# A change to a kernel

A Trainium2 kernel in raw Bass. Each change is traced through the code before it is run; then its result is given, and at the end why.

## The inputs

From the reference program:

~~~python
kernel_name = 'mk_xattn_ffn_d2_seqx_r8_3bed34'
~~~

The reference program's inputs, by name, type and shape:

~~~text
x: float32 [8, 256, 128]
ctx_1024: float32 [8, 256, 128]
L0_xattn_w_out: float32 [128, 128]
L0_xattn_b_out: float32 [128]
L0_ffn_Wr: float32 [128, 8]
L0_ffn_W1: float32 [8, 128, 512]
L0_ffn_W2: float32 [8, 512, 128]
L1_xattn_W_Q: float32 [128, 128]
L1_xattn_b_Q: float32 [128]
L1_xattn_W_K: float32 [128, 128]
L1_xattn_b_K: float32 [128]
L1_xattn_W_V: float32 [128, 128]
L1_xattn_b_V: float32 [128]
L1_xattn_W_O: float32 [128, 128]
L1_xattn_b_O: float32 [128]
L1_ffn_w_gate: float32 [384, 128]
L1_ffn_w_up: float32 [384, 128]
L1_ffn_w_down: float32 [128, 384]
~~~

## The kernel

This version passes the check below. Parts that the changes do not touch are left out, as marked.

~~~python
from contextlib import ExitStack
import concourse.bass as bass
from concourse import mybir
ALU = mybir.AluOpType
ACT = mybir.ActivationFunctionType
AX = mybir.AxisListType
F32 = mybir.dt.float32
BF16 = mybir.dt.bfloat16
I32 = mybir.dt.int32
I16 = mybir.dt.int16
U16 = mybir.dt.uint16
P = 128
B, S, D = 8, 256, 128
H, DK = 16, 8
NT = B * S // P
TPB = S // P
PAIRS = H // 2
QUADS = H // 4
E8 = 8
HID = 512
HC = HID // P
REG = B * S + P
MT = NT + E8 - 1
FF = 384
FC = FF // P
BLK = 32
EPS = 1e-5
ACT_QMAX = 2.0 ** 15 - 1.0
W_QMAX = 2.0 ** 3 - 1.0
TINY = 1e-12
Q_SLOT = (0, 0, 0, 1, 1, 2)
K_SLOT = (0, 1, 2, 0, 1, 0)
SLOTS = len(Q_SLOT)
SROW = 2 * DK
SROWS = SLOTS * SROW
MROW = P - 2 * 3
RING = 4
ISQ = float(DK) ** -0.5
MAGIC = 1.5 * 2.0 ** 23
NB = FC * B * S // 512
def emit(nc, A, out):
    ctx = ExitStack()
    with ctx:
        def sb(name, shape, dt=F32):
            return ctx.enter_context(nc.sbuf_tensor(name, shape, dt))
        sems = {}
        def sm(name, i=""):
            key = f"{name}_{i}"
            if key not in sems:
                sems[key] = ctx.enter_context(nc.semaphore(key))
            return sems[key]
        PER_LAYER = dict(ln_step=15 * (B + 6), st_done=8 * B, exp_done=8 * B, a_done=16 * B, red_done=16 * B, pv_done=4 * B,
                         parts_ready=B, q_evac=2 * B, mt_evac=B, mt_done=B, mx_ready=B, v_ready=B, xn_ready=B, bias_added=B,
                         xn2_ready=B, t_done=B, ot_evac=B, ont_done=B, ont_evac=B, ott_done=B, norm_done=B,
                         y_done=B, x_done=B,
                         q_loaded=16 * SLOTS * (B // RING), m_loaded=16 * (B // 2))
        def upto(name, L, n, i=""):
            return sm(name, i), n + L * PER_LAYER[name]
        T, V, G, C = nc.tensor, nc.vector, nc.gpsimd, nc.scalar
        ident = sb("ident", [P, P])
        identb = sb("identb", [P, P], BF16)
        ones = sb("ones", [P, P], BF16)
        before = sb("before", [P, P], BF16)
        x = sb("x", [P, NT, D])
        xn = sb("xn", [P, NT, D])
        ctxt = sb("ctxt", [P, NT, D])
        v1 = sb("v1", [P, NT, D])
        kstack = sb("kstack", [P, RING, 2, PAIRS, S], BF16)
        qstack = sb("qstack", [P, RING, PAIRS, S], BF16)
        qparts = sb("qparts", [P, 2, 3, S], BF16)
        qf = sb("qf", [P, 2, S])
        qr = sb("qr", [P, S])
        xnt = sb("xnt", [P, S])
        ex = sb("ex", [P, 4, 2, TPB, S])
        vpad = sb("vpad", [P, 2, TPB, H, 32])
        mx = sb("mx", [P, 2, TPB, 2, PAIRS])
        mr = sb("mr", [P, TPB, 2, PAIRS])
        mparts = sb("mparts", [P, TPB, 2, 3, PAIRS], BF16)
# ... lines 79 to 128 left out
        zt = sb("zt", [P, D])
        hg = sb("hg", [P, 2, HID])
        w3 = sb("w3", [P, 3 * FF])
        w3t = sb("w3t", [P, 3 * FF])
        w3i = sb("w3i", [P, 3 * FF], I16)
        wam = sb("wam", [P, 3 * FF // BLK])
        wrs = sb("wrs", [P, 3 * FF // BLK])
        sc = sb("sc", [P, 26])
        spare = sb("spare", [P, 1])
        am = sb("am", [P, 5, NB])
        ex_flat = ex[:, :, :, :, :].rearrange("p a b c d -> p (a b c d)")
        neg = ex_flat[0:3 * RING, 0:PAIRS * S // 2].bitcast(BF16)
        kst_f = kstack[:, :, :, :, :].rearrange("p a b c d -> p (a b c d)").bitcast(F32)
        qst_f = qstack[:, :, :, :].rearrange("p a b c -> p (a b c)").bitcast(F32)
        kd = [nc.dram_tensor(f"kd{i}", (SROWS, PAIRS, B * S), BF16, kind="Internal").ap() for i in range(2)]
        xs_d = nc.dram_tensor("xs_d", (E8 * REG + P, D), F32, kind="Internal").ap()
        ys_d = nc.dram_tensor("ys_d", (MT * P, D), F32, kind="Internal").ap()
        ps = [ctx.enter_context(nc.psum_tensor(f"ps{i}", [P, 512], F32)) for i in range(8)]
        st_bank = [[ps[0], ps[1]], [ps[2], ps[3]]]
        a_bank = [ps[4], ps[5]]
        o_bank, misc = ps[6], ps[7]
        x_v = A["x"].rearrange("b (t p) d -> p (b t) d", p=P)
        c_v = A["ctx_1024"].rearrange("b (t p) d -> p (b t) d", p=P)
        chains = {}
        def link(eng, ins, name):
            chains[name] = chains.get(name, 0) + 1
            ins.then_inc(sm(name), 1)
            eng.wait_ge(sm(name), chains[name])
        def perm(ap):
            return ap.rearrange("a (p r d) -> a d r p", r=2, d=DK)
        def as_perm(ap):
            return ap.rearrange("a (d r p) -> a d r p", r=2, d=DK)
        def flat(ap):
            return ap.rearrange("p a b -> p (a b)")
        def keys0_pe(pe):
            pe.wait_ge(sm("ident"), 1)
            keys0_chunks_pe(pe, (0, 1))
        def keys0_chunks_pe(pe, chunks):
            for c in chunks:
                pe.wait_ge(sm("cperm"), 4 * c + 4)
                for t in range(4):
                    last = T.transpose(ps[c][:, P * t:P * t + P], xn[:, 4 * c + t, :], ident[:, :])
                last.then_inc(sm("p_k", 0), 1)
        def keys1_pe(pe):
            pe.wait_ge(*upto("exp_done", 0, 8 * B))
            for c in range(4):
                for t in range(4):
                    last = T.transpose(ps[c][:, P * t:P * t + P], ctxt[:, 4 * c + t, :], ident[:, :])
                last.then_inc(sm("p_ct"), 1)
            pe.wait_ge(sm("ld_w"), 16 * 12)
            for c in range(4):
                pe.wait_ge(sm("a_ct"), c + 1)
                T.matmul(ps[c][:, :], wk[:, :], ctx_t[:, 512 * c:512 * c + 512], start=True, stop=True).then_inc(sm("p_k", 1), 1)
        def keys1_act(act):
            for c in range(4):
                act.wait_ge(sm("p_ct"), c + 1)
                C.copy(ctx_t[:, 512 * c:512 * c + 512], ps[c][:, :]).then_inc(sm("a_ct"), 1)
            act.wait_ge(sm("ld_w"), 16 * 12)
            act.wait_ge(sm("kd_stored", 0), 16 * SLOTS)
            for c in range(4):
                act.wait_ge(sm("p_k", 1), c + 1)
                for dst in (kr[:, 512 * c:512 * c + 512], kp[:, 0, 512 * c:512 * c + 512]):
                    C.activation(dst, ps[c][:, :], ACT.Identity, bias=bqk[:, 1:2]).then_inc(sm("a_k", 1), 1)
        def keys0_dve(dve, c):
            L, col = 0, slice(512 * c, 512 * c + 512)
            dve.wait_ge(sm("a_k", L), c + 1)
            link(dve, V.tensor_tensor(kr[:, col], ps[c][:, :], kp[:, 0, col], ALU.subtract), "dve_chain")
            link(dve, V.tensor_copy(kp[:, 1, col], kr[:, col]), "dve_chain")
            V.tensor_tensor(kp[:, 2, col], kr[:, col], kp[:, 1, col], ALU.subtract).then_inc(sm("d_k", L), 1)
        def keys_sp(sp, L):
            for i in range(SLOTS):
                keys_slot_sp(sp, L, i, slice(2 * S if L == 0 else 0, B * S), "kd_stored")
        def keys_slot_sp(sp, L, i, tokens, done):
            chunks = tokens.stop // 512 if tokens.stop > 512 else 1
            sp.wait_ge(sm("a_k", L), chunks * (1 + L))
            sp.wait_ge(sm("d_k", L), chunks)
            sp.dma_start(kd[L][SROW * i:SROW * i + SROW, :, tokens].rearrange("q p t -> (q p) t"), kp[:, K_SLOT[i], tokens]).then_inc(sm(done, L), 16)
        def values1_pe(pe, c):
            pe.wait_ge(sm("a_k", 1), 2 * c + 2)
            for t in range(4):
                k = P * (4 * c + t)
                last = T.matmul(ps[c][:, P * t:P * t + P], ctx_t[:, k:k + P], wv[:, :], start=(t == 0), stop=(t == 3), skip_group_check=True)
            last.then_inc(sm("p_v1"), 1)
        def values1_dve(dve, c):
            dve.wait_ge(sm("p_v1"), c + 1)
            V.tensor_tensor(v1[:, 4 * c:4 * c + 4, :], ps[c][:, :].rearrange("p (t d) -> p t d", t=4),
                            bv[:, :].unsqueeze(1).to_broadcast([P, 4, D]), ALU.add).then_inc(sm("d_v1"), 1)
        def prologue_sp(sp):
            for i in range(4):
                sp.dma_start(ctxt[:, 4 * i:4 * i + 4, :], c_v[:, 4 * i:4 * i + 4, :]).then_inc(sm("ld_ctx", i), 16)
            sp.wait_ge(sm("neg"), 1)
            sp.wait_ge(sm("kzero"), 4)
            for r in range(2):
                k = MROW + 3 * r
                sp.dma_start(kstack[k:k + 3, :, r, :, :].rearrange("k a p t -> k a (p t)"), neg).then_inc(sm("neg_stored"), 16)
            sp.wait_ge(sm("qzero"), 2)
            for n in range(2):
                for i in range(SLOTS):
                    keys_slot_sp(sp, 0, i, slice(S * n, S * n + S), ("kd_first", "kd_second")[n])
        def first_keys_sp(sp):
            sp.wait_ge(sm("kd_first", 0), 16 * SLOTS)
            for r in range(2):
                sp.dma_start(kstack[r:SROWS:2, 0, r, :, :], kd[0][r:SROWS:2, :, 0:S]).then_inc(sm("k_first"), 16)
        def prologue_act(act):
            act.dma_start(x[:, 0:4, :], x_v[:, 0:4, :]).then_inc(sm("ld_x", 0), 16)
            act.dma_start(x[:, 4:16, :], x_v[:, 4:16, :]).then_inc(sm("ld_x", 1), 16)
            with nc.allow_non_contiguous_dma(reason="two vectors of 128 elements"):
                for i, n in enumerate(("b_q", "b_k")):
                    act.dma_start(bqk[:, i:i + 1], A[n].unsqueeze(1)).then_inc(sm("ld_w"), 16)
            for dst, n in ((wq, "w_q"), (wk, "w_k"), (wv, "L1_xattn_W_V"), (wo[0], "w_out_t"), (wo[1], "L1_xattn_W_O"), (wr, "L0_ffn_Wr")):
                act.dma_start(dst[:, :], A[n]).then_inc(sm("ld_w"), 16)
            for dst, n in ((bo[0], "L0_xattn_b_out"), (bo[1], "L1_xattn_b_O"), (bv, "L1_xattn_b_V")):
                act.dma_start(dst[:, :], A[n].partition_broadcast(P)).then_inc(sm("ld_w"), 16)
            act.dma_start(w3[:, 2 * FF:3 * FF], A["L1_ffn_w_down"]).then_inc(sm("ld_w"), 16)
            keys0_chunks_act(act, (0, 1))
        def keys0_chunks_act(act, chunks):
            for c in chunks:
                act.wait_ge(sm("p_k", 0), c + 1)
                C.copy(kp[:, 0, 512 * c:512 * c + 512], ps[c][:, :]).then_inc(sm("a_k", 0), 1)
        def prologue_pool(pool):
            G.memset(ident[:, :], 0.0).then_inc(sm("pool_chain"), 1)
# ... lines 250 to 267 left out
        def prologue_pool_late(pool):
            link(pool, G.memset(vpad[:, :, :, :, :], 0.0), "pool_chain")
            for q in range(QUADS):
                for o in ((9 * q + DK,) if q < 3 else (DK, 9 + DK, 18 + DK)):
                    last = G.memset(vpad[:, :, :, 4 * q:4 * q + 4, o:o + 1], 1.0)
            link(pool, last, "pool_chain")
        def prologue_dve(dve):
            V.memset(neg, -1.0).then_inc(sm("neg"), 1)
            for i in (0, 1):
                V.memset(kst_f[:, 2048 * i:2048 * i + 2048], 0.0).then_inc(sm("kzero"), 1)
            cperm_dve(dve, range(8))
        def cperm_dve(dve, tiles):
            for t in tiles:
                if t % 4 == 0:
                    dve.wait_ge(sm("ld_ctx", t // 4), 16)
                V.tensor_copy(as_perm(xn[:, t, :]), perm(ctxt[:, t, :])).then_inc(sm("cperm"), 1)
        first_b, last_b = -5, B + 5
        steps = [(b, s) for b in range(first_b, last_b) for s in range(8)]
        LNB = -4
        def ok(b):
            return 0 <= b < B
        def transposed_at(b, s):
            return b + 3 if s == (3 if b < 0 else 6) and ok(b + 3) else None
        def queries_at(b, s):
            return b + 3 if s == (3 if b < 0 else 7) and ok(b + 3) else None
        def parts_at(b, s):
            n = b + 3 if b < 0 else b + 2
            return n if s == (1 if b < -1 else 4 if b < 0 else 0) and ok(n) and (b < 0 or n >= 3) else None
        def scores_at(b, s):
            g = 8 * b + s + 12
            return g // 8, g % 8
        def ln_cols(b):
            return (0 if ok(b + 4) else 2), (4 if ok(b - 2) else 2)
        def attention_sp(sp, L):
            for b, s in steps:
                if L == 0 and (b, s) == (-3, 0):
                    first_keys_sp(sp)
                n = b + 3 if b < 0 else b + 2
                if s == 0 and ok(n) and (b < 0 or n >= 3) and (L == 1 or b >= -2):
                    if n >= RING:
                        sp.wait_ge(*upto("st_done", L, 8 * (n - RING) + 8))
                    if L == 1 and n == 0:
                        sp.wait_ge(*upto("st_done", 0, 8 * B))
                    if L == 1 or n > 0:
                        sp.wait_ge(sm("kd_second" if L == 0 and n == 1 else "kd_stored", L), 16 * SLOTS)
                        for r in range(2):
                            sp.dma_start(kstack[r:SROWS:2, n % RING, r, :, :], kd[L][r:SROWS:2, :, S * n:S * n + S]).then_inc(sm(f"k_loaded{L}", n % RING), 16)
                n = parts_at(b, s) if b != -1 else 2 if s == 7 else None
                if n is not None:
                    sp.wait_ge(*upto("parts_ready", L, n + 1))
                    for i, c in enumerate(Q_SLOT):
                        k = SROW * i
                        sp.dma_start(qstack[k:k + SROW, n % RING, :, :], qparts[:, n % 2, c, :]).then_inc(sm("q_loaded", n % RING), 16)
                if L == 0 and (b, s) == (-2, 2):
                    keys_sp(sp, 0)
                if L == 0 and s == 2 and ok(b):
                    sp.dma_start(w12[:, 2 * HID * b:2 * HID * b + HID], A["L0_ffn_W1"][b]).then_inc(sm("ld_e"), 16)
                    o = 2 * HID * b + HID
                    sp.dma_start(w12[:, o:o + HID].rearrange("p (c d) -> p c d", c=HC), A["L0_ffn_W2"][b].rearrange("(c p) d -> p c d", p=P)).then_inc(sm("ld_e"), 16)
                if L == 0 and (b, s) == (0, 3):
                    for i, n in enumerate(("L1_ffn_w_gate", "L1_ffn_w_up")):
                        sp.dma_start(w3[:, FF * i:FF * i + FF].rearrange("p (c h) -> p c h", c=FC), A[n].rearrange("(c p) h -> p c h", p=P)).then_inc(sm("ld_e"), 16)
                if s == 6 and ok(b + 1):
                    n = b + 1
                    sp.wait_ge(*upto("mt_evac", L, n + 1))
                    sp.dma_start(qstack[MROW:P, n % RING, :, :], mt[:, n % 2, :]).then_inc(sm("m_loaded", n % 2), 16)
        def attention_pool(pool, L):
            vsrc = ctxt if L == 0 else v1
            def pl(ins):
                link(pool, ins, "pool_chain")
            for b, s in steps:
                if s == 2 and ok(b + 3):
                    n = b + 3
                    k = (b - 1) % 2
                    if L == 0:
                        pool.wait_ge(sm("p_k", 0), (2 * n + 1) // 4 + 1)
                    pool.wait_ge(*upto("ln_step", L, 15 * (b - LNB)))
                    for i in range(2):
                        t = 2 * n + i
                        dst = xn[:, t, :]
                        last = G.tensor_scalar(as_perm(dst) if L == 0 else dst, perm(x[:, t, :]) if L == 0 else x[:, t, :],
                                               nw[:, k, 1, i:i + 1], nmr[:, k, i:i + 1], ALU.mult, ALU.add)
                    last.then_inc(sm("xn_ready"), 1)
# ... lines 351 to 357 left out
                if s == 3 and ok(b + 1):
                    n = b + 1
                    if n >= 2:
                        pool.wait_ge(*upto("pv_done", L, 4 * (n - 2) + 4))
                    elif L == 0:
                        pool.wait_ge(sm("ld_ctx", 0), 16)
                    else:
                        pool.wait_ge(*upto("pv_done", 0, 4 * B))
                        pool.wait_ge(sm("d_v1"), 4)
                    if L == 0 and n % 2 == 0:
                        pool.wait_ge(sm("ld_ctx", n // 2), 16)
# ... lines 369 to 373 left out
                if s == 4 and ok(b + 1):
                    n = b + 1
                    pool.wait_ge(*upto("red_done", L, 16 * n + 16))
                    if n >= 1:
                        pool.wait_ge(*upto("mt_done", L, n))
                    m_, r_ = mx[:, n % 2], mr[:, :, :, :]
                    pl(G.tensor_scalar(mparts[:, :, :, 0, :], m_, 1.0, None, ALU.mult))
                    pl(G.tensor_tensor(r_, m_, mparts[:, :, :, 0, :], ALU.subtract))
# ... lines 382 to 384 left out
                if n is not None and b >= 0:
# ... lines 386 to 388 left out
                    if n >= 2:
                        pool.wait_ge(*upto("q_loaded", L, 96 * ((n - 2) // RING + 1), (n - 2) % RING))
                    pl(G.tensor_tensor(qr[:, :], qf[:, n % 2, :], qparts[:, n % 2, 0, :], ALU.subtract))
                    pl(G.tensor_scalar(qparts[:, n % 2, 1, :], qr[:, :], 1.0, None, ALU.mult))
# ... lines 393 to 399 left out
                if L == 1 and s == 6 and b < B - 6:
                    for t in range(0 if b == first_b else 2 * b + 12, 2 * b + 14):
                        G.indirect_dma_start(out=ctxt[:, t, :], out_offset=None, in_=ys_d,
                                             in_offset=bass.IndirectOffsetOnAxis(ap=gslot[:, t:t + 1], axis=0)).then_inc(sm("gathered", t // 2), 16)
                if s == 7 and ok(b - 2):
                    n = b - 2
                    pool.wait_ge(*upto("ln_step", L, 15 * (b - LNB + 1)))
                    for i in range(2):
                        t = 2 * n + i
                        last = G.tensor_scalar(xn[:, t, :], x[:, t, :], nw[:, b % 2, 1, 2 + i:3 + i], nmr[:, b % 2, 2 + i:3 + i], ALU.mult, ALU.add)
                    last.then_inc(sm("xn2_ready"), 1)
                    pool.wait_ge(*upto("xn2_ready", L, n + 1))
                if L == 0 and s == 7 and ok(b - 4):
                    n = b - 4
                    t = slice(2 * n, 2 * n + 2)
                    pool.wait_ge(sm("pos_red"), n + 1)
                    pl(G.tensor_scalar(ebase[:, t], m1[:, t], -float(REG), float(E8 * REG), ALU.mult, ALU.add))
                    pl(G.tensor_tensor(ebase[:, t], posf[:, t], ebase[:, t], ALU.add))
                    pl(G.tensor_copy(slot[:, t], ebase[:, t]))
                    for k in (2 * n, 2 * n + 1):
                        G.indirect_dma_start(out=xs_d, out_offset=bass.IndirectOffsetOnAxis(ap=slot[:, k:k + 1], axis=0),
                                             in_=xn[:, k, :], in_offset=None).then_inc(sm("scattered"), 16)
        def attention_act(act, L):
            for b, s in steps:
                if ok(b):
                    n = 8 * b + s
                    act.wait_ge(*upto("st_done", L, n + 1))
                    if n >= 4:
                        act.wait_ge(*upto("pv_done", L, (n - 4) // 2 + 1))
                    for r in range(2):
                        last = C.activation(ex[:, n % 4, r, :, :], st_bank[n % 2][r][:, :].rearrange("p (k q) -> p k q", k=2), ACT.Exp, scale=ISQ)
                    last.then_inc(sm("exp_done"), 1)
                n = transposed_at(b, s)
                if n is not None:
                    act.wait_ge(*upto("t_done", L, n + 1))
                    if L == 0:
                        if n >= 2:
                            act.wait_ge(*upto("parts_ready", L, n - 1))
                            act.wait_ge(*upto("q_loaded", L, 96 * ((n - 2) // RING + 1), (n - 2) % RING))
                        C.copy(qf[:, n % 2, :], misc[:, 0:S]).then_inc(sm("q_evac"), 1)
                        C.copy(qparts[:, n % 2, 0, :], misc[:, 0:S]).then_inc(sm("q_evac"), 1)
                    else:
                        C.copy(xnt[:, :], misc[:, 0:S]).then_inc(sm("xnt_evac"), 1)
                n = queries_at(b, s)
                if L == 1 and n is not None:
                    act.wait_ge(sm("qp_done"), n + 1)
                    if n >= 2:
                        act.wait_ge(*upto("parts_ready", L, n - 1))
                        act.wait_ge(*upto("q_loaded", L, 96 * ((n - 2) // RING + 1), (n - 2) % RING))
                    C.activation(qf[:, n % 2, :], misc[:, 0:S], ACT.Identity, bias=bqk[:, 0:1]).then_inc(sm("q_evac"), 1)
                    C.activation(qparts[:, n % 2, 0, :], misc[:, 0:S], ACT.Identity, bias=bqk[:, 0:1]).then_inc(sm("q_evac"), 1)
# ... lines 451 to 459 left out
                if s == 1 and ok(b - 1):
                    act.wait_ge(*upto("pv_done", L, 4 * b))
                    if b >= 2:
                        act.wait_ge(*upto("ott_done", L, b - 1))
# ... lines 464 to 476 left out
        def ln_dve(dve, L, b, u):
            c0, c1 = ln_cols(b)
            c = slice(c0, c1)
            ve, y, a, hv = (nw[:, b % 2, i, c] for i in range(4))
            if u > 14:
                return
            if ln_steps[0]:
                dve.wait_ge(sm("ln_step"), ln_steps[0])
            ln_steps[0] += 1
            if u == 0:
                for i in range(c0, c1):
                    t = 2 * (b + 4) + i if i < 2 else 2 * (b - 2) + i - 2
                    if i == 0 and L == 0:
                        dve.wait_ge(sm("ld_x", 0 if b + 4 < 2 else 1), 16)
                    if i == 2:
                        dve.wait_ge(*upto("x_done", L, b - 1))
                    if i == 0 and L == 1:
                        dve.wait_ge(sm("combined"), b + 5)
                    last = V.bn_stats(stat[:, b % 2, i, :], x[:, t, :])
            elif u == 1:
                for i in range(c0, c1):
                    last = V.bn_aggr(mv[:, b % 2, i, :], stat[:, b % 2, i, :])
            elif u == 2:
                last = V.tensor_scalar(ve, mv[:, b % 2, c, 1], EPS, None, ALU.add)
            elif u == 3:
                V.tensor_scalar(hv, ve, -0.5, None, ALU.mult)
                last = V.tensor_scalar(a.bitcast(I32), ve.bitcast(I32), 1, None, ALU.logical_shift_right)
            elif u == 4:
                if ok(b + 2):
                    dve.wait_ge(*upto("xn_ready", L, b + 3))
                if ok(b - 4):
                    dve.wait_ge(*upto("xn2_ready", L, b - 3))
                last = V.tensor_scalar(y.bitcast(I32), a.bitcast(I32), -1.0, float(0x5F3759DF), ALU.mult, ALU.add)
            elif u < 14:
                if u % 3 == 2:
                    last = V.tensor_tensor(a, y, y, ALU.mult)
                elif u % 3 == 0:
                    last = V.tensor_tensor(a, a, hv, ALU.mult)
                else:
                    last = V.scalar_tensor_tensor(y, a, 1.5, y, ALU.add, ALU.mult)
            else:
                last = V.scalar_tensor_tensor(nmr[:, b % 2, c], mv[:, b % 2, c, 0], -1.0, y, ALU.mult, ALU.mult)
            last.then_inc(sm("ln_step"), 1)
        def attention_dve(dve, L):
            def dl(ins):
                link(dve, ins, "dve_chain")
            for b, s in steps:
                n, p = scores_at(b, s)
                if L == 1 and s == 7 and ok(b + 5):
                    m = b + 5
                    dve.wait_ge(sm("gathered", m), 32)
                    for t in (2 * m, 2 * m + 1):
                        last = V.scalar_tensor_tensor(x[:, t, :], ctxt[:, t, :], gate[:, t:t + 1], x[:, t, :], ALU.mult, ALU.add)
                    last.then_inc(sm("combined"), 1)
                for r in range(2):
                    if ok(n):
                        u = 16 * n + 2 * p + r
                        dve.wait_ge(*upto("a_done", L, u + 1))
                        if n >= 2:
                            dve.wait_ge(*upto("mx_ready", L, n - 1))
                        V.reduce_max(mx[:, n % 2, :, r, p], a_bank[r][:, :].rearrange("q (t k) -> q t k", t=2), AX.X).then_inc(sm("red_done"), 1)
                    if ok(b + 4) or ok(b - 2):
                        ln_dve(dve, L, b, 2 * s + r)
                n = parts_at(b, s)
                if n is not None and b < 0:
                    dve.wait_ge(*upto("q_evac", L, 2 * n + 2))
                    if n >= 2:
                        dve.wait_ge(*upto("q_loaded", L, 16 * SLOTS * ((n - 2) // RING + 1), (n - 2) % RING))
                    dl(V.tensor_tensor(qr[:, :], qf[:, n % 2, :], qparts[:, n % 2, 0, :], ALU.subtract))
                    dl(V.tensor_copy(qparts[:, n % 2, 1, :], qr[:, :]))
                    V.tensor_tensor(qparts[:, n % 2, 2, :], qr[:, :], qparts[:, n % 2, 1, :], ALU.subtract).then_inc(sm("parts_ready"), 1)
                if L == 0 and (b, s) == (-4, 7):
                    keys0_dve(dve, 0)
                if L == 0 and (b, s) == (-3, 5):
                    cperm_dve(dve, range(8, NT))
                if L == 0 and (b, s) in ((-3, 6), (-3, 7), (-2, 0)):
                    keys0_dve(dve, 8 * b + s + 24 - 5)
                if L == 0 and s == 1 and ok(b - 3):
                    m = b - 3
# ... lines 556 to 559 left out
                if L == 0 and s in (2, 3, 4) and ok(b - 3):
# ... lines 561 to 568 left out
                    elif s == 3:
                        dve.wait_ge(sm("pri"), m + 1)
                        V.reduce_max(m1[:, tt], tmp[:, tt, :], AX.X).then_inc(sm("first"), 1)
                    else:
                        dve.wait_ge(sm("first"), m + 1)
                        V.tensor_tensor(oh[:, tt, :], tmp[:, tt, :], m1[:, tt].unsqueeze(2).to_broadcast([P, 2, E8]), ALU.is_equal).then_inc(sm("oh_done"), 1)
# ... lines 575 to 581 left out
                if L == 0 and s == 0 and ok(b - 4):
                    m = b - 4
                    tt = slice(2 * m, 2 * m + 2)
                    dve.wait_ge(sm("pos_evac"), m + 1)
                    V.reduce_sum(posf[:, tt], tmp[:, tt, :], AX.X).then_inc(sm("pos_red"), 1)
                if L == 1 and s == 0 and ok(b - 3):
                    m = b - 3
                    dve.wait_ge(*upto("xn2_ready", 1, m + 1))
                    V.reduce_max(am[:, 4, m:m + 1], flat(xn[:, 2 * m:2 * m + 2, :]), AX.X, apply_absolute_value=True).then_inc(sm("x_amax"), 1)
                if s == 2 and ok(b - 1):
                    dve.wait_ge(*upto("ott_done", L, b))
# ... lines 593 to 601 left out
                                               rec[:, 8 * t + 4:8 * t + 8, 0].unsqueeze(2).to_broadcast([P, 4, DK]), ALU.mult)
                    last.then_inc(sm("norm_done"), 1)
                if s == 4 and ok(b - 1):
                    dve.wait_ge(*upto("y_done", L, b))
                    dve.wait_ge(*upto("bias_added", L, b))
                    xx = x[:, 2 * b - 2:2 * b, :]
                    V.tensor_tensor(xx, misc[:, 0:S].rearrange("p (t d) -> p t d", t=2), xx, ALU.add).then_inc(sm("x_done"), 1)
        def attention_pe(pe, L):
            free = []
            def take():
                for s_, v in free:
                    pe.wait_ge(s_, v)
                free.clear()
            for b, s in steps:
                if ok(b):
                    n = 8 * b + s
                    if s == 0:
                        pe.wait_ge(*upto("m_loaded", L, 16 * (b // 2 + 1), b % 2))
                    if n >= 2:
                        pe.wait_ge(*upto("exp_done", L, n - 1))
                    for r in range(2):
                        for t in range(TPB):
                            last = T.matmul(st_bank[n % 2][r][:, S * t:S * t + S], kstack[:, b % RING, r, s, P * t:P * t + P],
                                            qstack[:, b % RING, s, :], start=(t == 0), stop=(t == 1), skip_group_check=True)
                    last.then_inc(sm("st_done"), 1)
                n, p = scores_at(b, s)
                if ok(n):
                    if p == 0:
                        pe.wait_ge(*upto("q_loaded", L, 96 * (n // RING + 1), n % RING))
                        if L == 0 and n == 0:
                            pe.wait_ge(sm("k_first"), 32)
                        elif L == 0:
                            pe.wait_ge(sm(f"k_loaded{L}", n % RING), 32 * (n // RING + (n % RING > 0)))
                        else:
                            pe.wait_ge(sm(f"k_loaded{L}", n % RING), 32 * (n // RING + 1))
                    for r in range(2):
                        u = 16 * n + 2 * p + r
                        if u >= 2:
                            pe.wait_ge(*upto("red_done", L, u - 1))
                        for t in range(TPB):
                            last = T.matmul(a_bank[r][:, S * t:S * t + S], qstack[0:MROW, n % RING, p, P * t:P * t + P],
                                            kstack[0:MROW, n % RING, r, p, :], start=(t == 0), stop=(t == 1), skip_group_check=True)
                        last.then_inc(sm("a_done"), 1)
                if s == 1 and ok(b - 1) or s in (3, 5, 7) and ok(b):
                    n, q = (b - 1, 3) if s == 1 else (b, (s - 3) // 2)
                    pe.wait_ge(*upto("exp_done", L, 8 * n + 2 * q + 2))
                    if q == 0:
                        pe.wait_ge(*upto("v_ready", L, n + 1))
                        if n >= 1:
                            pe.wait_ge(*upto("ot_evac", L, n))
                    for t in range(TPB):
                        for j in range(4):
                            h = 4 * q + j
                            last = T.matmul(o_bank[32 * j:32 * j + 32, S * (q // 3):S * (q // 3) + S], vpad[:, n % 2, t, h, :],
                                            ex[:, (8 * n + 2 * q + j // 2) % 4, j % 2, t, :],
                                            start=(q in (0, 3) and t == 0), stop=(q in (2, 3) and t == 1), skip_group_check=True)
                    last.then_inc(sm("pv_done"), 1)
                if L == 0 and s == 0 and ok(b - 3):
                    n = b - 3
                    pe.wait_ge(*upto("xn2_ready", 0, n + 1))
                    take()
                    for t in range(TPB):
                        last = T.transpose(misc[:, P * t:P * t + P], xn[:, 2 * n + t, :], ident[:, :])
                    last.then_inc(sm("t2_done"), 1)
# ... lines 666 to 734 left out
        def wbuf(i):
            return ex_flat[:, 2 * HID * (i % 4):2 * HID * (i % 4) + 2 * HID]
# ... lines 737 to 758 left out
        def experts_pool(pool):
            for c in range(4):
                col = slice(512 * c, 512 * c + 512)
                pool.wait_ge(sm("a_k", 1), 2 * c + 2)
                link(pool, G.tensor_tensor(kr[:, col], kr[:, col], kp[:, 0, col], ALU.subtract), "pool_chain")
                link(pool, G.tensor_copy(kp[:, 1, col], kr[:, col]), "pool_chain")
                G.tensor_tensor(kp[:, 2, col], kr[:, col], kp[:, 1, col], ALU.subtract).then_inc(sm("d_k", 1), 1)
            pool.wait_ge(sm("y_stored", 0), 16 * ((MT + 1) // 2))
            pool.wait_ge(sm("y_stored", 1), 16 * (MT // 2))
            pool.wait_ge(sm("tab_ready"), 1)
        def experts_act(act):
            act.wait_ge(sm("gdiff"), 1)
            C.activation(gate[:, :], gate[:, :], ACT.Exp).then_inc(sm("gexp"), 1)
            C.activation(spare[:, :], bqk[:, 0:1], ACT.Gelu)
            act.wait_ge(sm("consts"), 7)
# ... lines 774 to 778 left out
            for i in range(-1, MT):
# ... lines 780 to 790 left out
                if i == 16:
                    for k in range(3):
                        act.wait_ge(sm("wt_done"), k + 1)
                        C.copy(w3t[:, FF * k:FF * k + FF], ps[k][:, 0:FF]).then_inc(sm("wt_evac"), 1)
        def tables_dve(dve):
            def dl(ins):
                link(dve, ins, "dve_chain")
# ... lines 798 to 805 left out
            dl(V.tensor_tensor(cmp_[:, :, :], incl[:, :].unsqueeze(1).to_broadcast([P, MT, E8]), tidx[:, :].unsqueeze(2).to_broadcast([P, MT, E8]), ALU.is_le))
            V.reduce_sum(texpf[:, :], cmp_[:, :, :], AX.X).then_inc(sm("texpf"), 1)
            dve.wait_ge(sm("texpf"), 1)
            dl(V.tensor_tensor(cmp_[:, :, :], cmp_[:, :, :], ntile[:, :].unsqueeze(1).to_broadcast([P, MT, E8]), ALU.mult))
# ... lines 810 to 821 left out
        def experts_dve(dve):
            def dl(ins):
                link(dve, ins, "dve_chain")
# ... lines 825 to 828 left out
            dve.wait_ge(sm("ld_e"), 16 * (2 * E8 + 2))
            dve.wait_ge(*upto("pv_done", 0, 4 * B))
            for i in range(MT + 2):
                if i < MT:
# ... lines 833 to 856 left out
        def experts_pe(pe):
            keys1_pe(pe)
            pe.wait_ge(*upto("red_done", 0, 16 * B))
            pe.wait_ge(*upto("ot_evac", 0, B))
            for i in range(-1, MT + 1):
# ... lines 862 to 887 left out
                if i == 15:
                    pe.wait_ge(sm("wq_done"), 1)
                    pe.wait_ge(sm("d_v1"), 3)
                    for k in range(3):
                        for c in range(FC):
# ... lines 893 to 900 left out
        def gb(i):
            return kst_f[:, 512 * i:512 * i + 512]
        def ub(i):
            return u_blocks[i]
        def gib(i):
            return gi[:, 512 * i:512 * i + 512]
        def uib(i):
            return ui[:, 512 * i:512 * i + 512]
        def col(i):
            return sc[:, i:i + 1]
        def ff_sp(sp):
            o_v = out.rearrange("b (t p) d -> p (b t) d", p=P)
            for c in range(4):
                sp.wait_ge(sm("out_ready"), c + 1)
                sp.dma_start(o_v[:, 4 * c:4 * c + 4, :], x[:, 4 * c:4 * c + 4, :]).then_inc(sm("stored"), 16)
            sp.wait_ge(sm("stored"), 64)
        def ff_pool(pool):
            def gmax(k):
                pool.wait_ge(sm("max_own"), k + 1)
                G.partition_all_reduce(col(k + 8), col(k), P, bass.bass_isa.ReduceOp.max).then_inc(sm("max_all"), 1)
            gmax(0)
            gmax(1)
            gmax(2)
            gmax(3)
            gmax(4)
        def ff_act(act):
            C.activation(spare[:, :], bqk[:, 0:1], ACT.Sigmoid)
            for c in range(4):
                act.wait_ge(sm("xt_done"), c + 1)
                C.activation(xit[:, 512 * c:512 * c + 512], ps[4 + c][:, :], ACT.Copy, bias=-MAGIC).then_inc(sm("xt_evac"), 1)
            def evac(i):
                act.wait_ge(sm("gu_done"), i + 1)
                C.copy(gb(i) if i < NB else ub(i - NB), ps[i % 4][:, :]).then_inc(sm("gu_evac"), 1)
            for i in range(NB + 2):
                evac(i)
            act.wait_ge(sm("scales"), 1)
            for i in range(NB + 2):
                if i < NB:
                    C.activation(gib(i), gb(i), ACT.Copy, scale=col(17)).then_inc(sm("gi_done"), 1)
                if 1 <= i <= NB:
                    act.wait_ge(sm("gi_done"), i)
                    if i >= 5:
                        act.wait_ge(sm("sq_done"), (i - 5) // 2 + 1 if i % 2 else (i - 4) // 2)
                        act.wait_ge(sm("sq_act"), (i - 4) // 2)
                    C.activation(sig[(i - 1) % 4], gib(i - 1), ACT.Sigmoid, scale=col(16)).then_inc(sm("sg_done"), 1)
                if i >= 2 and i % 2:
                    act.wait_ge(sm("sg_done"), i - 1)
                    if i >= 6:
                        act.wait_ge(sm("p_done"), i - 5)
                    C.activation(sq[(i - 2) % 4], sig[(i - 2) % 4], ACT.Copy, scale=65536.0).then_inc(sm("sq_act"), 1)
                if i < 5:
                    evac(NB + 2 + 2 * i)
# ... lines 953 to 957 left out
            for i in range(NB):
                C.activation(gib(i), gb(i), ACT.Copy, scale=col(21)).then_inc(sm("ai_done"), 1)
                if 5 + i < NB:
                    up_int(act, 5 + i)
# ... lines 962 to 964 left out
        def up_int(act, i):
            if i == 0:
                act.wait_ge(sm("scales"), 2)
            C.activation(uib(i), ub(i), ACT.Copy, scale=col(19)).then_inc(sm("ui_done"), 1)
        def ff_dve(dve):
            def dl(ins):
                link(dve, ins, "dve_chain")
            def scale_of(m, true, dst, n):
                dl(V.tensor_tensor(col(m), col(m), col(true), ALU.mult))
                dl(V.tensor_scalar(col(dst), col(m), 1.0 / ACT_QMAX, TINY, ALU.mult, ALU.max))
                dl(V.reciprocal(col(dst + 1), col(dst)))
                V.tensor_tensor(col(dst + 1), col(dst + 1), col(true), ALU.mult).then_inc(sm("scales"), 1)
                dve.wait_ge(sm("scales"), n)
            dve.wait_ge(sm("x_amax"), B)
            V.reduce_max(col(0), am[:, 4, 0:B], AX.X).then_inc(sm("max_own"), 1)
            dve.wait_ge(sm("max_all"), 1)
            dl(V.tensor_scalar(col(14), col(8), 1.0 / ACT_QMAX, TINY, ALU.mult, ALU.max))
# ... lines 982 to 984 left out
            def amax(k, i, src):
                return V.reduce_max(am[:, k, i:i + 1], src, AX.X, apply_absolute_value=True)
# ... lines 987 to 989 left out
            dl(last)
            V.reduce_max(col(1), am[:, 0, 0:NB], AX.X).then_inc(sm("max_own"), 1)
            for i in range(2):
                dve.wait_ge(sm("gu_evac"), NB + i + 1)
# ... lines 994 to 996 left out
            def product(i):
                if i % 2:
                    dve.wait_ge(sm("sq_act"), i // 2 + 1)
                else:
                    dve.wait_ge(sm("sq_done"), i // 2 + 1)
                V.tensor_tensor(gb(i), gib(i), sq[i % 4], ALU.mult).then_inc(sm("p_done"), 1)
            for i in range(NB):
# ... lines 1004 to 1007 left out
                if i == 5:
                    dl(last)
                    V.reduce_max(col(2), am[:, 1, 0:NB], AX.X).then_inc(sm("max_own"), 1)
                if i == 7:
                    dve.wait_ge(sm("max_all"), 3)
# ... lines 1013 to 1026 left out
            dl(V.tensor_scalar(col(24), col(16), 1.0 / 65536.0, None, ALU.mult))
            V.reduce_max(col(3), am[:, 2, 0:NB], AX.X).then_inc(sm("max_own"), 1)
            dve.wait_ge(sm("max_all"), 4)
            scale_of(11, 24, 20, 3)
# ... lines 1031 to 1034 left out
                if i >= 1:
                    dve.wait_ge(sm("au_done"), i)
                    amax(3, i - 1, ub(i - 1))
            dve.wait_ge(sm("au_done"), NB)
            dl(amax(3, NB - 1, ub(NB - 1)))
            dl(V.tensor_tensor(col(25), col(20), col(18), ALU.mult))
            V.reduce_max(col(4), am[:, 3, 0:NB], AX.X).then_inc(sm("max_own"), 1)
            dve.wait_ge(sm("max_all"), 5)
            scale_of(12, 25, 22, 4)
            for i in range(NB):
                V.tensor_scalar(gb(i), ub(i), col(23), MAGIC, ALU.mult, ALU.add).then_inc(sm("o_magic"), 1)
            for c in range(4):
                down_dve(dve, c)
        def down_dve(dve, c):
            dve.wait_ge(sm("d_done"), c + 1)
            V.scalar_tensor_tensor(x[:, 4 * c:4 * c + 4, :], ps[4 + c][:, :].rearrange("p (t d) -> p t d", t=4), col(22),
                                   x[:, 4 * c:4 * c + 4, :], ALU.mult, ALU.add).then_inc(sm("out_ready"), 1)
        def ff_pe(pe):
            pe.wait_ge(*upto("exp_done", 1, 8 * B))
            pe.wait_ge(*upto("red_done", 1, 16 * B))
            pe.wait_ge(*upto("ot_evac", 1, B))
            for c in range(4):
                pe.wait_ge(sm("xq_done"), c + 1)
                for t in range(4):
                    last = T.transpose(ps[4 + c][:, P * t:P * t + P], xn[:, 4 * c + t, :], ident[:, :])
                last.then_inc(sm("xt_done"), 1)
            pe.wait_ge(sm("wt_evac"), 3)
            for i in range(2 * NB):
                k, j = i // NB, i % NB
                n, c = j // FC, j % FC
                pe.wait_ge(sm("xt_evac"), n + 1 if i < NB else 4)
                if i >= 4:
                    pe.wait_ge(sm("gu_evac"), i - 3)
                T.matmul(ps[i % 4][:, :], w3t[:, FF * k + P * c:FF * k + P * c + P], xit[:, 512 * n:512 * n + 512], start=True, stop=True).then_inc(sm("gu_done"), 1)
            for c in range(4):
                for f in range(FC):
                    pe.wait_ge(sm("o_int"), FC * c + f + 1)
                    for t in range(4):
                        k = P * t
                        last = T.matmul(ps[4 + c][:, P * t:P * t + P], gb(FC * c + f)[:, k:k + P], w3t[:, 2 * FF + P * f:2 * FF + P * f + P],
                                        start=(f == 0 and t == 0), stop=(f == FC - 1 and t == 3), skip_group_check=True)
                last.then_inc(sm("d_done"), 1)
        with nc.Block() as block:
            @block.sync
            def _(sp):
                prologue_sp(sp)
                attention_sp(sp, 0)
                experts_sp(sp)
                attention_sp(sp, 1)
                ff_sp(sp)
            @block.gpsimd
            def _(pool):
                prologue_pool(pool)
                attention_pool(pool, 0)
                experts_pool(pool)
                attention_pool(pool, 1)
                ff_pool(pool)
            @block.scalar
            def _(act):
                prologue_act(act)
                attention_act(act, 0)
                experts_act(act)
                attention_act(act, 1)
                ff_act(act)
            @block.vector
            def _(dve):
                prologue_dve(dve)
                attention_dve(dve, 0)
                experts_dve(dve)
                attention_dve(dve, 1)
                ff_dve(dve)
            @block.tensor
            def _(pe):
                keys0_pe(pe)
                attention_pe(pe, 0)
                experts_pe(pe)
                attention_pe(pe, 1)
                ff_pe(pe)
_INS = ["x", "ctx_1024", "L0_xattn_w_out", "L0_xattn_b_out", "L0_ffn_Wr", "L0_ffn_W1", "L0_ffn_W2", "L1_xattn_W_Q", "L1_xattn_b_Q",
        "L1_xattn_W_K", "L1_xattn_b_K", "L1_xattn_W_V", "L1_xattn_b_V", "L1_xattn_W_O", "L1_xattn_b_O", "L1_ffn_w_gate",
        "L1_ffn_w_up", "L1_ffn_w_down"]
def kernel(**inputs):
# ... lines 1117 to 1129 left out
    for name, a in laid.items():
        arrays[f"in_{name}"] = a
        aps[name] = nc.dram_tensor(f"in_{name}", a.shape, _mybir.dt.from_np(a.dtype), kind="ExternalInput").ap()
    out = nc.dram_tensor("out_0", (B, S, D), F32, kind="ExternalOutput").ap()
# ... lines 1134 to 1137 left out
~~~

## The check

Each version is built for the chip and then run in the instruction-level simulator with its race detector on. The run must end, and the outputs must be finite and agree with the reference within bounds. A version can fail by a data race, a semaphore race, a deadlock, NaN or inf, wrong values, a read of memory that it has not written, or a refusal by the build. The simulator fills memory that was never written with NaN and refuses most reads of bytes that still belong to an earlier tile.

## Change 1, to the kernel above

~~~diff
--- before.py
+++ after.py
@@ -49,7 +49,7 @@
             if key not in sems:
                 sems[key] = ctx.enter_context(nc.semaphore(key))
             return sems[key]
-        PER_LAYER = dict(ln_step=15 * (B + 6), st_done=8 * B, exp_done=8 * B, a_done=16 * B, red_done=16 * B, pv_done=4 * B,
+        PER_LAYER = dict(ln_step=15 * (B + 6), st_done=16 * B, exp_done=16 * B, a_done=16 * B, red_done=16 * B, pv_done=4 * B,
                          parts_ready=B, q_evac=2 * B, mt_evac=B, mt_done=B, mx_ready=B, v_ready=B, xn_ready=B, bias_added=B,
                          xn2_ready=B, t_done=B, ot_evac=B, ont_done=B, ont_evac=B, ott_done=B, norm_done=B,
                          y_done=B, x_done=B,
@@ -144,8 +144,7 @@
         xs_d = nc.dram_tensor("xs_d", (E8 * REG + P, D), F32, kind="Internal").ap()
         ys_d = nc.dram_tensor("ys_d", (MT * P, D), F32, kind="Internal").ap()
         ps = [ctx.enter_context(nc.psum_tensor(f"ps{i}", [P, 512], F32)) for i in range(8)]
-        st_bank = [[ps[0], ps[1]], [ps[2], ps[3]]]
-        a_bank = [ps[4], ps[5]]
+        st_bank, a_bank = ps[0:3], [ps[4], ps[5], ps[3]]
         o_bank, misc = ps[6], ps[7]
         x_v = A["x"].rearrange("b (t p) d -> p (b t) d", p=P)
         c_v = A["ctx_1024"].rearrange("b (t p) d -> p (b t) d", p=P)
@@ -170,7 +169,7 @@
                     last = T.transpose(ps[c][:, P * t:P * t + P], xn[:, 4 * c + t, :], ident[:, :])
                 last.then_inc(sm("p_k", 0), 1)
         def keys1_pe(pe):
-            pe.wait_ge(*upto("exp_done", 0, 8 * B))
+            pe.wait_ge(*upto("exp_done", 0, 16 * B))
             for c in range(4):
                 for t in range(4):
                     last = T.transpose(ps[c][:, P * t:P * t + P], ctxt[:, 4 * c + t, :], ident[:, :])
@@ -305,9 +304,9 @@
                 n = b + 3 if b < 0 else b + 2
                 if s == 0 and ok(n) and (b < 0 or n >= 3) and (L == 1 or b >= -2):
                     if n >= RING:
-                        sp.wait_ge(*upto("st_done", L, 8 * (n - RING) + 8))
+                        sp.wait_ge(*upto("st_done", L, 16 * (n - RING) + 16))
                     if L == 1 and n == 0:
-                        sp.wait_ge(*upto("st_done", 0, 8 * B))
+                        sp.wait_ge(*upto("st_done", 0, 16 * B))
                     if L == 1 or n > 0:
                         sp.wait_ge(sm("kd_second" if L == 0 and n == 1 else "kd_stored", L), 16 * SLOTS)
                         for r in range(2):
@@ -423,12 +422,12 @@
             for b, s in steps:
                 if ok(b):
                     n = 8 * b + s
-                    act.wait_ge(*upto("st_done", L, n + 1))
                     if n >= 4:
                         act.wait_ge(*upto("pv_done", L, (n - 4) // 2 + 1))
                     for r in range(2):
-                        last = C.activation(ex[:, n % 4, r, :, :], st_bank[n % 2][r][:, :].rearrange("p (k q) -> p k q", k=2), ACT.Exp, scale=ISQ)
-                    last.then_inc(sm("exp_done"), 1)
+                        u = 2 * n + r
+                        act.wait_ge(*upto("st_done", L, u + 1))
+                        C.activation(ex[:, n % 4, r, :, :], st_bank[u % 3][:, :].rearrange("p (k q) -> p k q", k=2), ACT.Exp, scale=ISQ).then_inc(sm("exp_done"), 1)
                 n = transposed_at(b, s)
                 if n is not None:
                     act.wait_ge(*upto("t_done", L, n + 1))
@@ -534,7 +533,7 @@
                         dve.wait_ge(*upto("a_done", L, u + 1))
                         if n >= 2:
                             dve.wait_ge(*upto("mx_ready", L, n - 1))
-                        V.reduce_max(mx[:, n % 2, :, r, p], a_bank[r][:, :].rearrange("q (t k) -> q t k", t=2), AX.X).then_inc(sm("red_done"), 1)
+                        V.reduce_max(mx[:, n % 2, :, r, p], a_bank[u % 3][:, :].rearrange("q (t k) -> q t k", t=2), AX.X).then_inc(sm("red_done"), 1)
                     if ok(b + 4) or ok(b - 2):
                         ln_dve(dve, L, b, 2 * s + r)
                 n = parts_at(b, s)
@@ -617,13 +616,14 @@
                     n = 8 * b + s
                     if s == 0:
                         pe.wait_ge(*upto("m_loaded", L, 16 * (b // 2 + 1), b % 2))
-                    if n >= 2:
-                        pe.wait_ge(*upto("exp_done", L, n - 1))
                     for r in range(2):
+                        u = 2 * n + r
+                        if u >= 3:
+                            pe.wait_ge(*upto("exp_done", L, u - 2))
                         for t in range(TPB):
-                            last = T.matmul(st_bank[n % 2][r][:, S * t:S * t + S], kstack[:, b % RING, r, s, P * t:P * t + P],
+                            last = T.matmul(st_bank[u % 3][:, S * t:S * t + S], kstack[:, b % RING, r, s, P * t:P * t + P],
                                             qstack[:, b % RING, s, :], start=(t == 0), stop=(t == 1), skip_group_check=True)
-                    last.then_inc(sm("st_done"), 1)
+                        last.then_inc(sm("st_done"), 1)
                 n, p = scores_at(b, s)
                 if ok(n):
                     if p == 0:
@@ -636,15 +636,17 @@
                             pe.wait_ge(sm(f"k_loaded{L}", n % RING), 32 * (n // RING + 1))
                     for r in range(2):
                         u = 16 * n + 2 * p + r
-                        if u >= 2:
-                            pe.wait_ge(*upto("red_done", L, u - 1))
+                        if u >= 3:
+                            pe.wait_ge(*upto("red_done", L, u - 2))
+                        if u == 2:
+                            pe.wait_ge(sm("d_k", 0) if L == 0 else sm("d_v1"), 4)
                         for t in range(TPB):
-                            last = T.matmul(a_bank[r][:, S * t:S * t + S], qstack[0:MROW, n % RING, p, P * t:P * t + P],
+                            last = T.matmul(a_bank[u % 3][:, S * t:S * t + S], qstack[0:MROW, n % RING, p, P * t:P * t + P],
                                             kstack[0:MROW, n % RING, r, p, :], start=(t == 0), stop=(t == 1), skip_group_check=True)
                         last.then_inc(sm("a_done"), 1)
                 if s == 1 and ok(b - 1) or s in (3, 5, 7) and ok(b):
                     n, q = (b - 1, 3) if s == 1 else (b, (s - 3) // 2)
-                    pe.wait_ge(*upto("exp_done", L, 8 * n + 2 * q + 2))
+                    pe.wait_ge(*upto("exp_done", L, 16 * n + 4 * q + 4))
                     if q == 0:
                         pe.wait_ge(*upto("v_ready", L, n + 1))
                         if n >= 1:
@@ -1050,7 +1052,7 @@
             V.scalar_tensor_tensor(x[:, 4 * c:4 * c + 4, :], ps[4 + c][:, :].rearrange("p (t d) -> p t d", t=4), col(22),
                                    x[:, 4 * c:4 * c + 4, :], ALU.mult, ALU.add).then_inc(sm("out_ready"), 1)
         def ff_pe(pe):
-            pe.wait_ge(*upto("exp_done", 1, 8 * B))
+            pe.wait_ge(*upto("exp_done", 1, 16 * B))
             pe.wait_ge(*upto("red_done", 1, 16 * B))
             pe.wait_ge(*upto("ot_evac", 1, B))
             for c in range(4):
~~~

### Trace

1. The diff, hunk by hunk.
- `PER_LAYER`: `st_done` and `exp_done` go from `8 * B` to `16 * B` (64 to 128 per layer).
- Banks: `st_bank` becomes ps[0..2], `a_bank` becomes [ps[4], ps[5], ps[3]]. ps[3] moves from the exp path to the max path.
- `keys1_pe`: waits `exp_done` for 16*B.
- `attention_sp`: two `st_done` waits are doubled.
- `attention_act`: the wait on `st_done` and the increment of `exp_done` happen per r, with u = 2n + r and bank u % 3.
- `attention_dve`: the reduction reads `a_bank[u % 3]`.
- `attention_pe`, st part: per-r wait `exp_done` u-2 and per-r increment.
- `attention_pe`, a part: wait `red_done` u-2, and at u == 2 a wait on `d_k` (L0) or `d_v1` (L1) for 4.
- `attention_pe`, PV: waits `exp_done` 16n + 4q + 4. `ff_pe`: 16*B.

2. Counts of st and exp. At n=0, u=0 and 1 write ps[0] and ps[1]. At n=1, u=2 writes ps[2]; u=3 waits `exp_done` >= 1, that is exp u=0, the reader of ps[0]. In the middle, n=20: u=40 waits 38 (exps 0..37) and 40 % 3 = 37 % 3 = 1. Last, u=127 waits 125 (exps 0..124), and 127 % 3 = 124 % 3 = 1. On ACT, `act.wait_ge(*upto("st_done", L, u + 1))` stands before each activation. In layer 1 the offset is 128, which equals 64 steps times 2 increments. Producer and consumer agree.

3. PV. Quad q of batch n needs exps of steps 8n+2q and 8n+2q+1, the last being u = 16n+4q+3, so the count is 16n+4q+4. For n=0, q=0 that is 4; for n=7, q=3 that is 128. The reuse of `ex[:, n % 4]` still rests on `pv_done`, and that wait stays before both activations. Closed.

4. Can the tighter wait close a cycle? Previously st of step n needed exps through n-2; now its r=1 half needs exp (n-1, r=0). ACT reaches that exp after the rest of its step n-2. A cycle needs ACT, at step n-2 or earlier, to await PE work of step n or later, or `pv_done` work of that kind.
- Exp n=6 needs `pv_done` 2, issued at PE step 5; st u=11 at step 5 needs exps through u=8 (n=4), which needs `pv_done` 1 from step 3.
- Exp n=8 needs 3, issued at step 7; st u=15 there needs exps through u=12 (n=6). Exp n=10 needs 4, issued at step 9, where st u=19 needs exps through u=16 (n=8).
- ACT at s == 1 awaits `pv_done` 4b, which PE issues in the same step. PE's st there needs only the exp of the step before.
The remaining ACT waits on PE are partly left out (lines 451 to 459, 464 to 476); no printed line makes one look two steps ahead. No cycle appears.

5. Counts of the a path. u = 16n + 2p + r runs 0..127 on PE and DVE alike, both with u % 3. u=3 waits `red_done` >= 1, reader of ps[4] at u=0. u=64 waits 62 (0..61), and 64 % 3 = 61 % 3 = 1. u=127 waits 125 (0..124), both 1 mod 3. DVE still waits `a_done` u+1. This wait is looser than before, so it adds no cycle.

6. First use of ps[3] by the a path in layer 0. u=2 falls at g = 1, which is 8b+s = -11, so (-2, 5). The earlier users are `keys0` chunk 3: PE transposes, an ACT copy, then the DVE subtract. `keys0_dve` runs for c=0 at (-4,7), c=1 at (-3,6), c=2 at (-3,7) and c=3 at (-2,0); its last op increments `d_k`. Value 4 means DVE passed `a_k` 4 and finished its read of ps[3], and `a_k` 4 means ACT finished its copy. So the new write is ordered.
Does the wait hang? The PE lines that issue chunks 2 and 3 are left out. However, the old u=2 waited `red_done` >= 1, the reduction DVE issues at (-2,4), after `keys0_dve(3)`. Chunk 3 on PE therefore had to precede u=2 already. Closed.

7. First use in layer 1. u=2 waits `d_v1` 4. `values1_dve` increments it once per c, and c=3 reads ps[3] last among the printed users: `keys1_pe` transposes and projection, ACT reads, then `values1_pe(c)`. The weight transposes evacuated by `C.copy(w3t..., ps[k][:, 0:FF])` use k=0..2 only. Could the expert matmuls use ps[3]? The loop body is left out. `experts_pe` waits `red_done` and `ot_evac` of layer 0 before its loop, which guards ps[4..6], while values occupy ps[0..3]; no printed line puts expert work in ps[3]. Pool also waits `d_v1` 4, so that value is reached.

8. Does layer 0's last reduction of ps[3] precede `keys1_pe`'s overwrite? The last u with u % 3 = 2 is 125. PE's last a wait gives only reductions 0..124, and `keys1_pe` waits only `exp_done` before its transposes. Suspicion: a bank race with DVE. However, PE at (7,0) waits `m_loaded` 64 on parity 1. Its DMA follows `mt_evac` 8, which evacuates the maxima of batch 7, and the pool splits those into `mparts` after `upto("red_done", L, 16 * n + 16)` = 128. The middle link (`mt_done`) is in left-out lines, but the data flow requires it. Every reduction, 125 included, is finished before PE passes (7,0), and `keys1_pe` comes later.

9. First st writes ps[0..2] have no wait for u < 3. In layer 0 the earlier DVE readers finished before the reductions that `m_loaded` of batch 0 requires. In layer 1 the `m_loaded` chain goes through layer-1 reductions, which DVE issues after `values1_dve`, and `mt_evac` follows the expert phase that holds the ACT evacuation of ps[0..2]. These three banks were unguarded in the same place before and are reached no earlier now.

10. `attention_sp`. For n=4 it waits `st_done` 16, all of batch 0, before refilling slot 0 of `kstack`; the query DMA into `qstack` follows in the same queue trip. For n=7 it waits 64, that is batches 0..3. Layer 1 n=0 waits 128. Closed.

11. Tail. `ff_pe` writes ps[3] through `ps[i % 4]` and waits `red_done` 1 for 256 and `exp_done` for 256 beforehand; all readers of the three a banks and three st banks are done.

12. Legality. Each half still writes [P, 512] fp32, one 2 KiB bank, with `start` on t=0 only, matching the rule in the Trainium skill's PSUM page that `first_mm` clears a whole bank and later groups there use disjoint columns. No two engines share a bank under the waits above. `u` in ACT and PE is assigned before use.

13. Weighing. The riskiest access is PE's write of ps[3], first at u=2 (closed by the `d_k`/`d_v1` wait) and then by `keys1_pe` after u=125 (closed by `m_loaded` through `red_done` 128). What remains is a stale `8 * B` or an expert use of ps[3] in left-out lines, with nothing printed in support. The forecast is that the version passes.

Verdict before the run: it passes the check (chance of passing: 86 in 100).

### Result

The version passed the check.

## Why change 1 passed

A near version failed with a data race:

~~~text
PsumBankConflict: PSUM bank conflict (core 0): PE WRITE(ps3) and the earlier Activation READ(ps3) both use PSUM bank 3, partitions 0-31, and nothing orders them: the earlier instruction is Activation instruction #20 and engine PE is only synchronized with Activation instructions through #18.
Prior Instruction I-1569 : ACT TensorCopy wait:S[p_k_0]>=4 out=[dt.bfloat16@c28_set+9728:[[14336, 128], [1, 512]]] in=[dt.float32@ps3_set:[[512, 128], [1, 512]]]  update:S[a_k_0]++1
[cut]
~~~

From that version to this one:

~~~diff
--- before.py
+++ after.py
@@ -145,5 +145,5 @@
         ys_d = nc.dram_tensor("ys_d", (MT * P, D), F32, kind="Internal").ap()
         ps = [ctx.enter_context(nc.psum_tensor(f"ps{i}", [P, 512], F32)) for i in range(8)]
-        st_bank, a_bank = ps[0:3], ps[3:6]
+        st_bank, a_bank = ps[0:3], [ps[4], ps[5], ps[3]]
         o_bank, misc = ps[6], ps[7]
         x_v = A["x"].rearrange("b (t p) d -> p (b t) d", p=P)
@@ -639,4 +639,6 @@
                         if u >= 3:
                             pe.wait_ge(*upto("red_done", L, u - 2))
+                        if u == 2:
+                            pe.wait_ge(sm("d_k", 0) if L == 0 else sm("d_v1"), 4)
                         for t in range(TPB):
                             last = T.matmul(a_bank[u % 3][:, S * t:S * t + S], qstack[0:MROW, n % RING, p, P * t:P * t + P],
~~~

The riskiest access is the max path's first write of ps[3], because key chunk 3 used that bank earlier: PE transposes it, ACT copies it out, DVE subtracts from it.

In the near version `a_bank = ps[3:6]`, so u = 0 at (-2, 4) takes ps[3] with no bank wait. The message names an ACT read of ps3 waiting `p_k_0` >= 4, the chunk 3 copy, against a PE write of ps3. PE was synchronized with ACT only through #18, and the copy is #20. The PE instruction is not named; it is likely u = 0.

Now u = 0 and u = 1 take ps[4] and ps[5], which no chunk uses, and ps[3] comes at u = 2 behind `pe.wait_ge(sm("d_k", 0) if L == 0 else sm("d_v1"), 4)`. `keys0_dve` waits `a_k` for c + 1 before its read and increments `d_k` last, so 4 covers both readers. In layer 1, `d_v1` 4 covers the last printed value read. From u = 3 the `red_done` wait of u - 2 covers the previous reader of each bank.

The deciding rule comes from the message and the Trainium skill's PSUM page: two engines on one bank and quadrant need an order.

On a chip. No chip run of this version is shown, and a pass in the simulator leaves that open.

The trace in hindsight. The forecast was right. Step 6 decided it: it found chunk 3's transposes, copy and subtract on ps[3] and closed them through `a_k` and `d_k` at 4. Step 8 rightly covers reduction u = 125 before `keys1_pe` by `m_loaded` 64 and `red_done` 128. Steps 4, 6, 7, 8 and 9 lean on left-out lines: other ACT waits, the PE issue of chunks 2 and 3, expert banks, the `mt_done` link, and who evacuates `mt`. The pass settles, for the simulator, that no cycle forms and that no expert work in ps[3] races with the max path.

To carry over. When a rotation of PSUM banks takes over a bank that an earlier phase used, find every last reader of that bank on each engine and the wait that orders the first new write after it; the reuse wait inside the rotation starts only on the second round.
